# A change to a kernel

A Trainium2 kernel in raw Bass. Each change is traced through the code before it is run; then its result is given, and at the end why.

## The inputs

From the reference program:

~~~python
kernel_name = 'mk_seq_preln_d1_jaxref_r4_333e51'
~~~

The reference program's inputs, by name, type and shape:

~~~text
L0_attn_u: float32 [8, 1024, 256]
L0_attn_W_in: float32 [2088, 256]
L0_attn_conv_w: float32 [544, 1, 4]
L0_attn_conv_b: float32 [544]
L0_attn_dt_bias: float32 [8]
L0_attn_A_log: float32 [8]
L0_attn_D_param: float32 [8]
L0_attn_ln_gamma: float32 [512]
L0_attn_ln_beta: float32 [512]
L0_attn_W_gate: float32 [512, 512]
L0_attn_b_gate: float32 [512]
L0_attn_W_out: float32 [256, 1024]
L0_ffn_W_fc: float32 [1024, 256]
L0_ffn_ln_w: float32 [1024]
L0_ffn_ln_b: float32 [1024]
L0_ffn_W_proj: float32 [256, 1024]
~~~

## The kernel

This version passes the check below.

~~~python
from contextlib import ExitStack
import numpy as np
import concourse.bass as bass
import concourse.mybir as mybir
from concourse.alu_op_type import AluOpType as ALU
P = 128
T = 512
NBLK = 16
NCH = 4
DM = 256
DI = 512
SW = 64.0
SMALL = {}
_at = 0
for _n, _w in (("dtb", 8), ("alog", 8), ("dcol", 4), ("lng", 4), ("lnb", 4), ("bg", 4), ("cw", 20), ("cb", 5),
               ("lnw", 8), ("lnbf", 8)):
    SMALL[_n] = (_at, _at + _w)
    _at += _w
NSMALL = _at
class Engine:
    def __init__(self, sem):
        self.sem = sem
        self.count = 0
        self.queue = []
        self.met = {}
    def wait(self, *tokens):
        for t in tokens:
            if t is None:
                continue
            if isinstance(t, list):
                self.wait(*t)
                continue
            sem, value = t
            if self.met.get(id(sem), 0) >= value:
                continue
            self.met[id(sem)] = value
            self.queue.append(lambda e, sem=sem, value=value: e.wait_ge(sem, value))
    def do(self, waits, name, *args, **kw):
        self.wait(*waits)
        self.count += 1
        sem = self.sem
        method = {
            "matmul": lambda e: e.matmul(*args, **kw), "transpose": lambda e: e.transpose(*args, **kw),
            "activation": lambda e: e.activation(*args, **kw),
            "tensor_tensor": lambda e: e.tensor_tensor(*args, **kw),
            "tensor_scalar": lambda e: e.tensor_scalar(*args, **kw),
            "scalar_tensor_tensor": lambda e: e.scalar_tensor_tensor(*args, **kw),
            "tensor_copy": lambda e: e.tensor_copy(*args, **kw), "memset": lambda e: e.memset(*args, **kw),
            "bn_stats": lambda e: e.bn_stats(*args, **kw), "bn_aggr": lambda e: e.bn_aggr(*args, **kw),
        }[name]
        self.queue.append(lambda e: method(e).then_inc(sem, 1))
        return (sem, self.count)
    def quiet(self, name, *args, **kw):
        if name == "matmul":
            self.queue.append(lambda e: e.matmul(*args, **kw))
        else:
            self.queue.append(lambda e: e.transpose(*args, **kw))
    def dma(self, waits, sem, value, out, in_):
        self.wait(*waits)
        self.queue.append(lambda e: e.dma_start(out, in_).then_inc(sem, 16))
        return (sem, value)
def build(nc, x_d, small_d, const_d, win_d, wg_d, wout_d, wfc_d, wpj_d, out_d):
    f32 = mybir.dt.float32
    f16 = mybir.dt.float16
    ACT = mybir.ActivationFunctionType
    ctx = ExitStack()
    with ctx:
        def sb(name, shape, dt=f32):
            return ctx.enter_context(nc.sbuf_tensor(name, shape, dt))
        def sem(name):
            return ctx.enter_context(nc.semaphore(name))
        PE, V, A, G, SP = (Engine(sem(n)) for n in ("s_pe", "s_dve", "s_act", "s_pool", "s_sp"))
        s_x = [sem(f"s_x{n}") for n in range(3)]
        s_o = [sem(f"s_o{n}") for n in range(2)]
        s_w = [sem(f"s_w{n}") for n in range(7)]
        small = sb("small", [P, NSMALL])
        const = sb("const", [P, 5 * P])
        ident, maskf, smask = const[:, 0:P], const[:, P:2 * P], const[:, 3 * P:4 * P]
        rep = const[0:16, 4 * P:5 * P]
        ul = sb("ul", [P, 2, P], f16)
        upto, after = ul[:, 0, :], ul[:, 1, :]
        def sm(n):
            return small[:, SMALL[n][0]:SMALL[n][1]]
        NIN = 1024 + 512 + 48 + 8
        XS0, BC0, DT0 = 1024, 1536, 1584
        win = sb("win", [P, 2, 2, NIN], f16)
        wg = sb("wg", [P, 2, 4, DI], f16)
        wout = sb("wout", [P, 2, 8, DM], f16)
        wfc = sb("wfc", [P, 2, 1024], f16)
        wpj = sb("wpj", [P, 8, DM], f16)
        r0 = sb("r0", [P, DM])
        aneg = sb("aneg", [P, 8])
        bgh = sb("bgh", [P, 4])
        cws = sb("cws", [P, 5, 4])
        gam = sb("gam", [P, 4])
        x = sb("x", [P, 3, NCH, DM])
        x2 = sb("x2", [P, 2, NCH, DM])
        xn = sb("xn", [P, NCH, DM])
        xnT = sb("xnT", [P, 2, 2, T], f16)
        x3T = sb("x3T", [P, 2, 2, T], f16)
        cat = sb("cat", [P, 2, 2, 4, T], f16)
        caty = sb("caty", [P, 2, 4, T], f16)
        xbuf = sb("xbuf", [P, 5, T + 3])
        cv = sb("cv", [P, 2, 5, T])
        ct = sb("ct", [16, T])
        sz = sb("sz", [P, 2, T])
        Xd = sb("Xd", [P, NCH, T])
        EM = sb("EM", [P, 8, P])
        rh = sb("rh", [P, 2, 8, P], f16)
        ec = sb("ec", [P, T])
        dec = sb("dec", [P, NCH])
        BE = sb("BE", [P, NCH, 8, 16])
        yT = sb("yT", [P, 4, T])
        yhl = sb("yhl", [P, 2, 4, T], f16)
        th = sb("th", [P, T])
        gy = th
        h = sb("h", [P, NCH, 1024])
        hT = sb("hT", [P, 2, 8, T], f16)
        st1 = sb("st1", [P, NCH, 6])
        mv1 = sb("mv1", [P, NCH, 2])
        rs1 = sb("rs1", [P, NCH])
        st3 = sb("st3", [P, NCH, 6])
        mv3 = sb("mv3", [P, NCH, 2])
        rs3 = sb("rs3", [P, NCH])
        sty = sb("sty", [P, NCH, 6])
        mvy = sb("mvy", [P, NCH, 2])
        rsy = sb("rsy", [P, NCH])
        sth = sb("sth", [P, NCH, 2, 6])
        mvh = sb("mvh", [P, NCH, 2])
        rsh = sb("rsh", [P, NCH])
        u = sb("u", [P, 2, NCH, 8])
        dtt = sb("dtt", [P, 6, NCH, 8])
        ahl = sb("ahl", [P, 2, NCH, 8], f16)
        arep = th[:, :].bitcast(f16).rearrange("p (q c e n) -> p q c e n", q=2, c=NCH, e=8)
        esuf = sb("esuf", [P, NCH, 8])
        Gm = sb("Gm", [P, 2, P])
        ones = Gm[:, 0, :]
        S = sb("S", [P, 3, P])
        banks = [ctx.enter_context(nc.psum_tensor(f"bank{n}", [P, T], f32)) for n in range(8)]
        free = [(b, None) for b in banks]
        def take():
            return free.pop(0)
        def give(bank, token):
            free.append((bank, token))
        dn = {}
        dn["halo_src"] = V.do([], "memset", xbuf[:, 4, :], 0.0)
        x_v = x_d.rearrange("b (i c p) d -> (b i) p c d", c=NCH, p=P)
        out_v = out_d.rearrange("b (i c p) d -> (b i) p c d", c=NCH, p=P)
        def load_x(i):
            return SP.dma([dn.get(("x_read", i - 3))], s_x[i % 3], 16 * (i // 3 + 1), x[:, i % 3, :, :], x_v[i])
        dn["x", 0] = load_x(0)
        tc = SP.dma([], s_w[0], 16, const[:, :], const_d)
        ts = SP.dma([], s_w[1], 16, small[:, :], small_d)
        wst = h[:, :, :].rearrange("p c f -> p (c f)")[:, 0:2 * NIN].rearrange("p (k n) -> p k n", k=2)
        for k in range(2):
            wsrc = win_d[k * P:(k + 1) * P, :]
            for n, (a, b, o) in enumerate(((0, 1024, 0), (1536, 2048, XS0), (2048, 2064, BC0), (2064, 2080, BC0 + 32),
                                           (2080, 2088, DT0))):
                tw = SP.dma([], s_w[2], 16 * (5 * k + n + 1), wst[:, k, o:o + b - a], wsrc[:, a:b])
        wgs, wos = yT[:, :, :], Xd[:, :, :].rearrange("p c t -> p (c t)").rearrange("p (k n) -> p k n", k=8)
        hTf = hT[:, :, :, :].rearrange("p a f t -> p (a f t)").bitcast(f32)
        wfs, wps = hTf[:, 0:2048], hTf[:, 2048:4096]
        twg = SP.dma([], s_w[3], 16, wgs, wg_d.rearrange("(k p) n -> p k n", p=P))
        two = SP.dma([], s_w[4], 16, wos, wout_d.rearrange("(k p) n -> p k n", p=P))
        twf = SP.dma([], s_w[5], 16, wfs.rearrange("p (k n) -> p k n", k=2), wfc_d.rearrange("(k p) n -> p k n", p=P))
        twp = SP.dma([], s_w[6], 16, wps.rearrange("p (k n) -> p k n", k=8), wpj_d.rearrange("(k p) n -> p k n", p=P))
        pad = V.do([], "memset", wst[:, :, BC0 + 16:BC0 + 32], 0.0)
        t_ones = V.do([], "memset", ones, 1.0)
        t_ul = V.do([tc], "tensor_copy", ul[:, :, :], const[:, P:3 * P].rearrange("p (a b) -> p a b", a=2))
        t_cw = V.do([ts], "tensor_scalar", cws[:, :, :], sm("cw").rearrange("p (j k) -> p j k", j=5), 1.0 / SW, None,
                    ALU.mult)
        t_bg = V.do([ts], "tensor_scalar", bgh[:, :], sm("bg"), 0.5, None, ALU.mult)
        a = A.do([tw, pad, ts, tc], "activation", win[:, 0, :, :], wst, ACT.Copy, scale=SW)
        t_win = V.do([a, tw], "scalar_tensor_tensor", win[:, 1, :, :].rearrange("p k n -> p (k n)"),
                     wst.rearrange("p k n -> p (k n)"), SW, win[:, 0, :, :].rearrange("p k n -> p (k n)"),
                     ALU.mult, ALU.subtract)
        dn["h_free"] = t_win
        a = A.do([ts], "activation", aneg[:, :], sm("alog"), ACT.Exp)
        t_an = V.do([a], "tensor_scalar", aneg[:, :], aneg[:, :], -1.0, None, ALU.mult)
        def prep_rest():
            a1 = A.do([twg], "activation", wg[:, 0, :, :], wgs, ACT.Copy, scale=SW)
            dn["wg"] = V.do([a1], "scalar_tensor_tensor", wg[:, 1, :, :].rearrange("p k n -> p (k n)"),
                            wgs.rearrange("p k n -> p (k n)"), SW, wg[:, 0, :, :].rearrange("p k n -> p (k n)"),
                            ALU.mult, ALU.subtract)
            for half, s in ((0, SW), (1, SW / 2)):
                k0 = 4 * half
                a1 = A.do([two], "activation", wout[:, 0, k0:k0 + 4, :], wos[:, k0:k0 + 4, :], ACT.Copy, scale=s)
                dn["wout"] = V.do([a1], "scalar_tensor_tensor",
                                  wout[:, 1, k0:k0 + 4, :].rearrange("p k n -> p (k n)"),
                                  wos[:, k0:k0 + 4, :].rearrange("p k n -> p (k n)"), s,
                                  wout[:, 0, k0:k0 + 4, :].rearrange("p k n -> p (k n)"), ALU.mult, ALU.subtract)
            yield 0
            habs = h[:, 0:2, :].rearrange("p c f -> p (c f)")
            hab2 = h[:, 2:4, :].rearrange("p c f -> p (c f)")
            a1 = A.do([twf, t_win], "activation", habs, wfs, ACT.Abs, accum_out=gam[:, 0:1])
            a2 = A.do([twp], "activation", hab2, wps, ACT.Abs, accum_out=gam[:, 1:2])
            b, f = take()
            m = PE.do([a1, a2, t_ones, f], "matmul", b[:, 0:2], ones, gam[:, 0:2], start=True, stop=True)
            dn["Gm_read", 0] = m
            v = V.do([m], "tensor_scalar", gam[:, 2:4], b[:, 0:2], 1.0 / 262144.0, 1e-6, ALU.mult, ALU.add)
            v = V.do([v], "tensor_scalar", gam[:, 2:4], gam[:, 2:4], 0.5, None, ALU.mult)
            v = V.do([v], "tensor_scalar", gam[:, 0:2], gam[:, 2:4], -1.0, None, ALU.mult)
            give(b, v)
            yield 0
            neg = h[:, 0:2, :].rearrange("p c f -> p (c f)")
            for n, (src, dst) in enumerate(((wfs, wfc[:, :, :].rearrange("p k n -> p (k n)")),
                                            (wps, wpj[:, :, :].rearrange("p k n -> p (k n)")))):
                below = V.do([v, a2], "tensor_scalar", neg, src, gam[:, n:n + 1], None, ALU.is_lt)
                v = V.do([below], "scalar_tensor_tensor", dst, src, gam[:, 2 + n:3 + n], neg, ALU.is_gt, ALU.subtract)
                yield 0
            dn["wq"] = v
            bhl = hT[:, :, 0:2, :].rearrange("p a f t -> p a (f t)").rearrange("p a (k m) -> p a k m", k=8)
            bsrc = sm("lnbf").unsqueeze(2).broadcast_to([P, 8, P])
            v1 = V.do([v], "tensor_copy", bhl[:, 0], bsrc)
            v2 = V.do([v1], "tensor_tensor", bhl[:, 1], bsrc, bhl[:, 0], ALU.subtract)
            b, f = take()
            PE.wait(v1, v2, f)
            for k in range(8):
                for part in range(2):
                    m = PE.do([], "matmul", b[:, 0:DM], bhl[:, part, k, :], wpj[:, k, :],
                              start=(k == 0 and part == 0), stop=(k == 7 and part == 1))
            dn["r0"] = V.do([m], "tensor_copy", r0[:, :], b[:, 0:DM])
            give(b, dn["r0"])
            dn["hT_read"] = m
            dn["h_free"] = v
            yield 0
        mhalf = sb("mhalf", [P, NCH])
        t_mh = V.do([], "memset", mhalf[:, :], -0.5)
        def rsqrt(waits, dst, var):
            v = V.do(waits, "tensor_scalar", dst, var, 1e-5, None, ALU.add)
            return G.do([v, t_mh], "tensor_tensor", dst, dst, mhalf[:, 0:dst.shape[1]], ALU.pow)
        def ln_T(src, src_t, st, mv, rs, dst, key, i):
            for c in range(NCH):
                b1 = V.do([src_t], "bn_stats", st[:, c, :], src[:, c, :])
            for c in range(NCH):
                b2 = V.do([b1], "bn_aggr", mv[:, c, :], st[:, c, :])
            r = rsqrt([b2], rs[:, :], mv[:, :, 1])
            yield 0
            n = [V.do([r, dn.get("xn_read")], "tensor_scalar", xn[:, c, :], src[:, c, :], mv[:, c, 0:1],
                      rs[:, c:c + 1], ALU.subtract, ALU.mult) for c in range(NCH)]
            dn[key, "norm", i] = n[-1]
            for k in range(2):
                b, f = take()
                PE.wait(f, tc)
                for c in range(NCH):
                    m = PE.do([n[c]], "transpose", b[:, c * P:(c + 1) * P], xn[:, c, k * P:(k + 1) * P], ident)
                a = A.do([m, dn.get((key, "read", i - 1))], "activation", dst[:, 0, k, :], b[:, :], ACT.Copy)
                v = V.do([a], "tensor_tensor", dst[:, 1, k, :], b[:, :], dst[:, 0, k, :], ALU.subtract)
                give(b, v)
            dn["xn_read"] = m
            dn[key, i] = v
            yield 0.88
        def three(b_ap, lhs, rhs, waits, ks):
            PE.wait(*waits)
            seq = [(k, q) for k in ks for q in ((0, 0), (0, 1), (1, 0))]
            for n, (k, (p, q)) in enumerate(seq):
                if n + 1 < len(seq):
                    PE.quiet("matmul", b_ap, lhs(p, k), rhs(q, k), start=(n == 0), stop=False)
                else:
                    m = PE.do([], "matmul", b_ap, lhs(p, k), rhs(q, k), start=False, stop=True)
            return m
        def gen_a(i):
            if i + 1 < NBLK:
                dn["x", i + 1] = load_x(i + 1)
            yield from ln_T(x[:, i % 3], dn["x", i], st1, mv1, rs1, xnT, "xnT", i)
            ready = dn["xnT", i]
            def fm(col, width, b):
                return three(b[0:width, :], lambda p, k: win[:, p, k, col:col + width], lambda q, k: xnT[:, q, k, :],
                             [ready, t_win, free_t], range(2))
            b, free_t = take()
            for c in range(NCH):
                m = three(b[:, 8 * c:8 * c + 8], lambda p, k: xnT[:, p, k, c * P:(c + 1) * P],
                          lambda q, k: win[:, q, k, DT0:DT0 + 8], [ready, t_win, free_t], range(2))
            dn["u", i] = V.do([m, dn.get(("u_read", i - 2))], "scalar_tensor_tensor", u[:, i % 2, :, :],
                              b[:, 0:32].rearrange("p (c e) -> p c e", c=NCH), 1.0 / SW,
                              sm("dtb").unsqueeze(1).broadcast_to([P, NCH, 8]), ALU.mult, ALU.add)
            give(b, dn["u", i])
            yield 0.7
            if i % 2 == 0:
                halo = V.do([dn.get("halo_src")], "memset", xbuf[:, :, 0:3], 0.0)
            else:
                halo = V.do([dn["halo_src"]], "tensor_copy", xbuf[:, :, 0:3], xbuf[:, :, T:T + 3])
            cs = cv[:, i % 2]
            cfree = dn.get(("cv_read", i - 2))
            for j in (4, 0, 1, 2, 3):
                w = 48 if j == 4 else P
                b, free_t = take()
                m = fm(BC0 if j == 4 else XS0 + j * P, w, b)
                a1 = A.do([m, halo], "activation", xbuf[0:w, j, 3:T + 3], b[0:w, :], ACT.Copy)
                a2 = A.do([cfree, t_cw], "activation", cs[0:w, j, :], b[0:w, :], ACT.Identity,
                          scale=cws[0:w, j, 3:4], bias=sm("cb")[0:w, j:j + 1])
                give(b, a2)
                v = a2
                for k in (2, 1, 0):
                    v = V.do([a1, v], "scalar_tensor_tensor", cs[0:w, j, :], xbuf[0:w, j, k:k + T],
                             cws[0:w, j, k:k + 1], cs[0:w, j, :], ALU.mult, ALU.add)
                if j == 4:
                    dn["conv4", i] = v
                yield 1.3
            dn["halo_src"] = v
            A.wait(dn["conv4", i])
            A.do([], "activation", cs[0:16, 4, :], cs[0:16, 4, :], ACT.Silu)
            for g in range(2):
                dn["xs", i] = A.do([v], "activation", cs[:, 2 * g:2 * g + 2, :], cs[:, 2 * g:2 * g + 2, :], ACT.Silu)
            yield 0
            for j in range(4):
                b, free_t = take()
                m = fm(j * P, P, b)
                a = A.do([m, dn.get(("sz_read", j % 2))], "activation", sz[:, j % 2, :], b[:, :], ACT.Silu, scale=1.0 / SW)
                give(b, a)
                yield 1.3
                b, free_t = take()
                m = fm(DI + j * P, P, b)
                v = V.do([m, a], "scalar_tensor_tensor", sz[:, j % 2, :], b[:, :], 1.0 / SW, sz[:, j % 2, :],
                         ALU.mult, ALU.mult)
                give(b, v)
                a = A.do([v, dn.get(("cat_read", i - 2))], "activation", cat[:, i % 2, 0, j, :], sz[:, j % 2, :], ACT.Copy)
                dn["sz_read", j % 2] = G.do([a, dn.get(("cat_read", i - 2))], "tensor_tensor", cat[:, i % 2, 1, j, :], sz[:, j % 2, :], cat[:, i % 2, 0, j, :],
                                     ALU.subtract)
                yield 1.3
            dn["xnT", "read", i] = m
            dn["cat", i] = dn["sz_read", 1]
        def gen_b(i):
            cs = cv[:, i % 2]
            ui = u[:, i % 2]
            e_, w_, l_, dt, a_, d_ = (dtt[:, n] for n in range(6))
            v0 = V.do([dn["u", i], dn.get("dt_read")], "scalar_tensor_tensor", e_, ui, -1.0, ui, ALU.mult, ALU.min)
            t_ct = A.do([dn["conv4", i], dn.get("ct_read")], "activation", ct[:, :], cs[32:48, 4, :], ACT.Silu)
            A.queue.append(lambda e: e.preload_act_table_set("natural_log_exp_and_others"))
            a0 = A.do([v0], "activation", e_, e_, ACT.Exp)
            v1 = V.do([a0], "tensor_scalar", w_, e_, 1.0, None, ALU.add)
            v2 = V.do([v1], "scalar_tensor_tensor", d_, w_, 1.0, e_, ALU.subtract, ALU.subtract)
            a1 = A.do([v1], "activation", l_, w_, ACT.Ln)
            v3 = V.do([a1], "scalar_tensor_tensor", dt, ui, 0.0, l_, ALU.max, ALU.add)
            dn["u_read", i] = v3
            t_dt = V.do([v3, v2], "tensor_tensor", dt, dt, d_, ALU.subtract)
            v4 = V.do([t_dt, t_an], "tensor_tensor", a_, dt, aneg[:, :].unsqueeze(1).broadcast_to([P, NCH, 8]),
                      ALU.mult)
            v5 = V.do([v4, dn.get("ahl_read")], "tensor_copy", ahl[:, 0], a_)
            t_a = V.do([v5], "tensor_tensor", ahl[:, 1], a_, ahl[:, 0], ALU.subtract)
            v6 = V.do([t_a, dn.get("gy_read")], "tensor_copy", arep[:, 0], ahl[:, 0].unsqueeze(3).broadcast_to([P, NCH, 8, 16]))
            v7 = V.do([], "tensor_copy", arep[:, 1], ahl[:, 1].unsqueeze(3).broadcast_to([P, NCH, 8, 16]))
            def seg(c):
                for q in range(2):
                    t = G.do([t_a, dn.get("rh_read"), t_ul], "tensor_tensor", rh[:, q],
                             ahl[:, q, c, :].unsqueeze(2).broadcast_to([P, 8, P]),
                             upto.unsqueeze(1).broadcast_to([P, 8, P]), ALU.mult)
                dn["rh", i, c] = t
            seg(0)
            yield 0
            b, f = take()
            PE.wait(v7, f, t_ul)
            for c in range(NCH):
                for q in range(2):
                    m = PE.do([], "matmul", b[:, c * P:(c + 1) * P], arep[:, q, c, :, :], upto,
                              start=(q == 0), stop=(q == 1))
            t_ec = A.do([m, dn.get("ec_read")], "activation", ec[:, :], b[:, :], ACT.Exp)
            give(b, t_ec)
            b, f = take()
            PE.wait(f)
            for q in range(2):
                m = PE.do([t_a], "matmul", b[:, 0:32], after, ahl[:, q].rearrange("p c e -> p (c e)"),
                          start=(q == 0), stop=(q == 1))
            t_es = A.do([m, dn.get("esuf_read")], "activation", esuf[:, :, :].rearrange("p c e -> p (c e)"),
                        b[:, 0:32], ACT.Exp)
            give(b, t_es)
            yield 0.5
            for j in range(4):
                t_xd = A.do([dn["xs", i], dn.get("yT_read")], "activation", yT[:, j, :], cs[:, j, :], ACT.Copy,
                            scale=sm("dcol")[:, j:j + 1])
            b, f = take()
            m = PE.do([t_ct, dn["xs", i], f], "matmul", b[:, :], rep, ct[:, :], start=True, stop=True)
            t_dc = V.do([t_ec], "tensor_copy", dec[:, :], ec[:, :].rearrange("p (c t) -> p c t", c=NCH)[:, :, P - 1])
            t_ce = V.do([m, t_dc], "tensor_tensor", ec[:, :], b[:, :], ec[:, :], ALU.mult)
            give(b, t_ce)
            b, f = take()
            PE.wait(f)
            for c in range(NCH):
                m = PE.do([], "transpose", b[:, 16 * c:16 * c + 16], cs[0:16, 4, c * P:(c + 1) * P],
                          ident[0:16, 0:16])
            t_be = V.do([m, t_es, dn.get("BE_read")], "tensor_tensor", BE[:, :, :, :],
                        b[:, 0:64].rearrange("p (c n) -> p c n", c=NCH).unsqueeze(2).broadcast_to([P, NCH, 8, 16]),
                        esuf[:, :, :].unsqueeze(3).broadcast_to([P, NCH, 8, 16]), ALU.mult)
            dn["esuf_read"] = t_be
            give(b, t_be)
            yield 1.2
            bu, fu = take()
            PE.wait(fu)
            for c in range(NCH):
                cc = slice(c * P, (c + 1) * P)
                first = i % 2 == 0 and c == 0
                b, f = take()
                m = PE.do([f], "matmul", b[:, 0:P], cs[0:16, 4, cc], ct[:, cc], start=True, stop=True)
                t_g = V.do([m, dn.get(("Gm_read", c % 2))], "tensor_tensor", Gm[:, c % 2, :], b[:, 0:P], maskf,
                           ALU.mult)
                give(b, t_g)
                b, f = take()
                PE.wait(f)
                for j in range(4):
                    m = PE.do([], "transpose", b[:, j * P:(j + 1) * P], cs[:, j, cc], ident)
                t_X = V.do([m, t_dt, dn.get("Xd_read"), dn.get("wout")], "tensor_tensor",
                           Xd[:, c, :].rearrange("p (e q) -> p e q", e=8), b[:, :].rearrange("p (e q) -> p e q", e=8),
                           dt[:, c, :].unsqueeze(2).broadcast_to([P, 8, 64]), ALU.mult)
                give(b, t_X)
                yield 0.7
                for half in range(2):
                    b, f = take()
                    PE.wait(f, dn["rh", i, c])
                    for q in range(2):
                        m = PE.do([], "matmul", b[:, :], after,
                                  rh[:, q, 4 * half:4 * half + 4, :].rearrange("p e t -> p (e t)"),
                                  start=(q == 0), stop=(q == 1))
                    t_E = A.do([m, dn.get("EM_read")], "activation",
                               EM[:, 4 * half:4 * half + 4, :].rearrange("p e t -> p (e t)"), b[:, :], ACT.Exp)
                    give(b, t_E)
                dn["rh_read"] = m
                if c + 1 < NCH:
                    seg(c + 1)
                else:
                    dn["ahl_read"] = dn["rh", i, c]
                t_M = V.do([t_E, t_g], "tensor_tensor", EM[:, :, :], EM[:, :, :],
                           Gm[:, c % 2, :].unsqueeze(1).broadcast_to([P, 8, P]), ALU.mult)
                dn["Gm_read", c % 2] = t_M
                yield 0.9
                for j in range(4):
                    m = PE.do([t_X, t_be], "matmul", bu[32 * j:32 * j + 32, cc],
                              BE[:, c, 2 * j:2 * j + 2, :].rearrange("p e n -> p (e n)"), Xd[:, c, j * P:(j + 1) * P],
                              start=True, stop=True)
                so, sn = dn.get("slot", 0), (dn.get("slot", 0) + 1) % 3
                dn["slot"] = sn
                if first:
                    v = V.do([m, dn.get(("S_read", sn)), tc], "tensor_tensor", S[:, sn, :], bu[:, cc], smask, ALU.mult)
                else:
                    v = V.do([m, dn.get(("S_read", sn)), dn["S"], t_ce], "scalar_tensor_tensor", S[:, sn, :],
                             S[:, so, :], dec[:, c:c + 1], bu[:, cc], ALU.mult, ALU.add)
                    v = V.do([v], "tensor_tensor", S[:, sn, :], S[:, sn, :], smask, ALU.mult)
                s_old = dn.get("S")
                dn["S"] = v
                if c == NCH - 1:
                    give(bu, v)
                    dn["BE_read"] = m
                yield 0.3
                b, f = take()
                PE.wait(f, t_M, t_ce)
                off = None
                for j in range(4):
                    for e in range(2):
                        m = PE.do([], "matmul", b[64 * e:64 * e + 64, j * P:(j + 1) * P],
                                  Xd[:, c, j * P + 64 * e:j * P + 64 * e + 64], EM[:, 2 * j + e, :],
                                  start=True, stop=first, skip_group_check=True)
                    if not first:
                        m = off = PE.do([s_old, off], "matmul", b[:, j * P:(j + 1) * P], S[32 * j:32 * j + 32, so, :],
                                  ec[32 * j:32 * j + 32, cc], start=False, stop=True, skip_group_check=True)
                dn["EM_read"] = m
                dn["S_read", so] = m
                t_y = V.do([m, t_xd], "tensor_tensor", yT[:, :, cc], yT[:, :, cc],
                           b[:, :].rearrange("p (j t) -> p j t", j=4), ALU.add)
                give(b, t_y)
                yield 1.4
                b, f = take()
                PE.wait(f)
                for j in range(4):
                    mt = PE.do([t_y], "transpose", b[:, j * P:(j + 1) * P], yT[:, j, cc], ident)
                v = V.do([mt], "bn_stats", sty[:, c, :], b[:, :])
                v = V.do([v], "bn_aggr", mvy[:, c, :], sty[:, c, :])
                v = rsqrt([v], rsy[:, c:c + 1], mvy[:, c, 1:2])
                t_n = V.do([v], "tensor_scalar", Xd[:, c, :], b[:, :], mvy[:, c, 0:1], rsy[:, c:c + 1],
                           ALU.subtract, ALU.mult)
                give(b, t_n)
                yield 0.45
            dn["ec_read"] = m
            dn["cv_read", i] = [m, t_xd]
            dn["ct_read"] = m
            dn["dt_read"] = t_X
            for j in range(4):
                b, f = take()
                PE.wait(f, t_n)
                for c in range(NCH):
                    m = PE.do([], "transpose", b[:, c * P:(c + 1) * P], Xd[:, c, j * P:(j + 1) * P], ident)
                a = A.do([m, mt], "activation", yT[:, j, :], b[:, :], ACT.Identity, scale=sm("lng")[:, j:j + 1],
                         bias=sm("lnb")[:, j:j + 1])
                give(b, a)
                a = A.do([a, dn.get("yhl_read")], "activation", yhl[:, 0, j, :], yT[:, j, :], ACT.Copy)
                t_yl = G.do([a, dn.get("yhl_read")], "tensor_tensor", yhl[:, 1, j, :], yT[:, j, :], yhl[:, 0, j, :], ALU.subtract)
                yield 0.45
            dn["Xd_read"] = m
            for g in range(4):
                b, f = take()
                m = three(b[:, :], lambda p, k: wg[:, p, k, g * P:(g + 1) * P], lambda q, k: yhl[:, q, k, :],
                          [f, t_yl, dn["wg"]], range(4))
                a = A.do([m, dn.get("gy_read"), t_bg], "activation", th[:, :], b[:, :], ACT.Tanh, scale=0.5 / SW,
                         bias=bgh[:, g:g + 1])
                give(b, a)
                v = V.do([a, t_yl], "scalar_tensor_tensor", gy[:, :], th[:, :], 1.0, yT[:, g, :],
                         ALU.add, ALU.mult)
                a = A.do([v, dn.get("caty_read")], "activation", caty[:, 0, g, :], gy[:, :], ACT.Copy)
                t_gl = G.do([a, dn.get("caty_read")], "tensor_tensor", caty[:, 1, g, :], gy[:, :], caty[:, 0, g, :], ALU.subtract)
                dn["gy_read"] = t_gl
                yield 2.6
            dn["yT_read"] = [v, t_yl]
            dn["yhl_read"] = m
            for g in range(2):
                b, f = take()
                for c in (2 * g, 2 * g + 1):
                    def lhs(p, k):
                        t = cat[:, i % 2, p, k, :] if k < 4 else caty[:, p, k - 4, :]
                        return t[:, c * P:(c + 1) * P]
                    m = three(b[:, (c % 2) * DM:(c % 2 + 1) * DM], lhs, lambda q, k: wout[:, q, k, :],
                              [f, t_gl, dn["cat", i], dn["wout"]], range(8))
                    yield 2.6
                v = V.do([m, dn["x", i], dn.get(("x2_read", i - 2))], "scalar_tensor_tensor",
                         x2[:, i % 2, 2 * g:2 * g + 2, :].rearrange("p c d -> p (c d)"), b[:, :], 1.0 / SW,
                         x[:, i % 3, 2 * g:2 * g + 2, :].rearrange("p c d -> p (c d)"), ALU.mult, ALU.add)
                give(b, v)
            dn["cat_read", i] = m
            dn["caty_read"] = m
            dn["x_read", i] = v
            dn["x2", i] = v
            yield 0
        def gen_c(i):
            xi = x2[:, i % 2]
            yield from ln_T(xi, dn["x2", i], st3, mv3, rs3, x3T, "x3T", i)
            t_r = [G.do([dn["x3T", "norm", i], dn["r0"]], "tensor_tensor", xi[:, 2 * g:2 * g + 2, :],
                        xi[:, 2 * g:2 * g + 2, :], r0[:, :].unsqueeze(1).broadcast_to([P, 2, DM]), ALU.add)
                   for g in range(2)]
            t_h = []
            for c in range(NCH):
                for n in range(2):
                    b, f = take()
                    PE.wait(f, dn["x3T", i], dn["wq"])
                    for k in range(2):
                        for p in range(2):
                            m = PE.do([], "matmul", b[:, :], x3T[:, p, k, c * P:(c + 1) * P],
                                      wfc[:, k, n * T:(n + 1) * T], start=(k == 0 and p == 0), stop=(k == 1 and p == 1))
                    a = A.do([m, dn["h_free"]], "activation", h[:, c, n * T:(n + 1) * T], b[:, :], ACT.Gelu)
                    give(b, a)
                    v = V.do([a], "bn_stats", sth[:, c, n, :], h[:, c, n * T:(n + 1) * T])
                    yield 0.9
                v = V.do([v], "bn_aggr", mvh[:, c, :], sth[:, c, :, :].rearrange("p n s -> p (n s)"))
                v = rsqrt([v], rsh[:, c:c + 1], mvh[:, c, 1:2])
                t_h.append(V.do([v], "tensor_scalar", h[:, c, :], h[:, c, :], mvh[:, c, 0:1], rsh[:, c:c + 1],
                                ALU.subtract, ALU.mult))
            dn["x3T", "read", i] = m
            for k in range(8):
                b, f = take()
                PE.wait(f)
                for c in range(NCH):
                    m = PE.do([t_h[c]], "transpose", b[:, c * P:(c + 1) * P], h[:, c, k * P:(k + 1) * P], ident)
                a = A.do([m, dn["hT_read"]], "activation", hT[:, 0, k, :], b[:, :], ACT.Copy,
                         scale=sm("lnw")[:, k:k + 1])
                v = V.do([a], "scalar_tensor_tensor", hT[:, 1, k, :], b[:, :], sm("lnw")[:, k:k + 1], hT[:, 0, k, :],
                         ALU.mult, ALU.subtract)
                give(b, v)
                yield 0.45
            dn["h_free"] = m
            for g in range(2):
                b, f = take()
                PE.wait(f, v)
                for c in (2 * g, 2 * g + 1):
                    for k in range(8):
                        for p in range(2):
                            m = PE.do([], "matmul", b[:, (c % 2) * DM:(c % 2 + 1) * DM],
                                      hT[:, p, k, c * P:(c + 1) * P], wpj[:, k, :], start=(k == 0 and p == 0),
                                      stop=(k == 7 and p == 1))
                    yield 1.75
                vo = V.do([m, t_r[g]], "tensor_tensor", xi[:, 2 * g:2 * g + 2, :].rearrange("p c d -> p (c d)"),
                          b[:, :], xi[:, 2 * g:2 * g + 2, :].rearrange("p c d -> p (c d)"), ALU.add)
                give(b, vo)
            dn["hT_read"] = m
            dn["x2_read", i] = SP.dma([vo], s_o[i % 2], 16 * (i // 2 + 1), out_v[i], xi)
            yield 0
        def run(gens):
            live = [[0.0, total, g] for total, g in gens]
            while live:
                at = min(live, key=lambda s: s[0] / s[1])
                try:
                    at[0] += next(at[2]) + 0.05
                except StopIteration:
                    live.remove(at)
        run([(20.0, gen_a(0)), (1.0, prep_rest())])
        for i in range(NBLK + 1):
            gens = []
            if i < NBLK:
                gens.append((40.0, gen_b(i)))
            if i + 1 < NBLK:
                gens.append((20.0, gen_a(i + 1)))
            if i >= 1:
                gens.append((18.0, gen_c(i - 1)))
            run(gens)
        SP.wait(dn["x2_read", NBLK - 2], dn["x2_read", NBLK - 1])
        block = ctx.enter_context(nc.Block())
        @block.sync
        def _(eng):
            for q in SP.queue:
                q(eng)
        @block.gpsimd
        def _(eng):
            for q in G.queue:
                q(eng)
        @block.scalar
        def _(eng):
            for q in A.queue:
                q(eng)
        @block.vector
        def _(eng):
            for q in V.queue:
                q(eng)
        @block.tensor
        def _(eng):
            for q in PE.queue:
                q(eng)
def kernel(**inputs):
    import concourse.bacc as bacc
    from concourse.bass_utils import run_bass_kernel_spmd
    g = {n: np.asarray(v) for n, v in inputs.items()}
    f = np.float32
    def cols(v, k):
        return np.ascontiguousarray(v.reshape(k, P).T)
    def spread(v):
        return np.broadcast_to(v, (P, v.shape[0]))
    cw = np.zeros((P, 5, 4), f)
    cb = np.zeros((P, 5), f)
    w, bias = g["L0_attn_conv_w"][:, 0, :], g["L0_attn_conv_b"]
    for j in range(4):
        cw[:, j, :] = w[j * P:(j + 1) * P]
        cb[:, j] = bias[j * P:(j + 1) * P]
    cw[0:16, 4], cw[32:48, 4] = w[512:528], w[528:544]
    cb[0:16, 4], cb[32:48, 4] = bias[512:528], bias[528:544]
    small = np.concatenate([
        spread(g["L0_attn_dt_bias"]), spread(g["L0_attn_A_log"]), cols(np.repeat(g["L0_attn_D_param"], 64), 4),
        cols(g["L0_attn_ln_gamma"], 4), cols(g["L0_attn_ln_beta"], 4), cols(g["L0_attn_b_gate"], 4),
        cw.reshape(P, 20), cb, cols(g["L0_ffn_ln_w"], 8), cols(g["L0_ffn_ln_b"], 8)], axis=1)
    r = np.arange(P)
    const = np.concatenate([
        np.eye(P, dtype=f), (r[:, None] <= r[None, :]).astype(f), (r[:, None] > r[None, :]).astype(f),
        ((r[:, None] // 16) % 2 == r[None, :] // 64).astype(f), (r[:, None] == r[None, :] % 16).astype(f)], axis=1)
    arrays = {
        "x": g["L0_attn_u"], "small": np.ascontiguousarray(small), "consts": const,
        "win": np.ascontiguousarray(g["L0_attn_W_in"].T), "wg": np.ascontiguousarray(g["L0_attn_W_gate"].T),
        "wout": np.ascontiguousarray(g["L0_attn_W_out"].T), "wfc": np.ascontiguousarray(g["L0_ffn_W_fc"].T),
        "wpj": np.ascontiguousarray(g["L0_ffn_W_proj"].T),
    }
    nc = bacc.Bacc("TRN2", target_bir_lowering=False, num_devices=1)
    args = [nc.dram_tensor("in_" + n, v.shape, mybir.dt.from_np(v.dtype), kind="ExternalInput").ap()
            for n, v in arrays.items()]
    out = nc.dram_tensor("out_y", (8, 1024, DM), mybir.dt.float32, kind="ExternalOutput").ap()
    build(nc, *args, out)
    res = run_bass_kernel_spmd(nc, [{"in_" + n: v for n, v in arrays.items()}], core_ids=[0])
    return res.results[0]["out_y"]
~~~

## The check

Each version is built for the chip and then run in the instruction-level simulator with its race detector on. The run must end, and the outputs must be finite and agree with the reference within bounds. A version can fail by a data race, a semaphore race, a deadlock, NaN or inf, wrong values, a read of memory that it has not written, or a refusal by the build. The simulator fills memory that was never written with NaN and refuses most reads of bytes that still belong to an earlier tile.

## Change 1, to the kernel above

~~~diff
--- before.py
+++ after.py
@@ -70,7 +70,8 @@
         def sem(name):
             return ctx.enter_context(nc.semaphore(name))
         PE, V, A, G, SP = (Engine(sem(n)) for n in ("s_pe", "s_dve", "s_act", "s_pool", "s_sp"))
-        s_x = [sem(f"s_x{n}") for n in range(3)]
+        s_x = [sem(f"s_x{n}") for n in range(2)]
+        s_r = [sem(f"s_r{n}") for n in range(2)]
         s_o = [sem(f"s_o{n}") for n in range(2)]
         s_w = [sem(f"s_w{n}") for n in range(7)]
         small = sb("small", [P, NSMALL])
@@ -93,7 +94,7 @@
         bgh = sb("bgh", [P, 4])
         cws = sb("cws", [P, 5, 4])
         gam = sb("gam", [P, 4])
-        x = sb("x", [P, 3, NCH, DM])
+        x = sb("x", [P, 2, NCH, DM])
         x2 = sb("x2", [P, 2, NCH, DM])
         xn = sb("xn", [P, NCH, DM])
         xnT = sb("xnT", [P, 2, 2, T], f16)
@@ -105,7 +106,7 @@
         ct = sb("ct", [16, T])
         sz = sb("sz", [P, 2, T])
         Xd = sb("Xd", [P, NCH, T])
-        EM = sb("EM", [P, 8, P])
+        EM = sb("EM", [P, 2, 8, P])
         rh = sb("rh", [P, 2, 8, P], f16)
         ec = sb("ec", [P, T])
         dec = sb("dec", [P, NCH])
@@ -147,7 +148,7 @@
         x_v = x_d.rearrange("b (i c p) d -> (b i) p c d", c=NCH, p=P)
         out_v = out_d.rearrange("b (i c p) d -> (b i) p c d", c=NCH, p=P)
         def load_x(i):
-            return SP.dma([dn.get(("x_read", i - 3))], s_x[i % 3], 16 * (i // 3 + 1), x[:, i % 3, :, :], x_v[i])
+            return SP.dma([dn.get(("xnT", "norm", i - 2))], s_x[i % 2], 16 * (i // 2 + 1), x[:, i % 2, :, :], x_v[i])
         dn["x", 0] = load_x(0)
         tc = SP.dma([], s_w[0], 16, const[:, :], const_d)
         ts = SP.dma([], s_w[1], 16, small[:, :], small_d)
@@ -262,7 +263,7 @@
         def gen_a(i):
             if i + 1 < NBLK:
                 dn["x", i + 1] = load_x(i + 1)
-            yield from ln_T(x[:, i % 3], dn["x", i], st1, mv1, rs1, xnT, "xnT", i)
+            yield from ln_T(x[:, i % 2], dn["x", i], st1, mv1, rs1, xnT, "xnT", i)
             ready = dn["xnT", i]
             def fm(col, width, b):
                 return three(b[0:width, :], lambda p, k: win[:, p, k, col:col + width], lambda q, k: xnT[:, q, k, :],
@@ -323,6 +324,7 @@
         def gen_b(i):
             cs = cv[:, i % 2]
             ui = u[:, i % 2]
+            t_res = SP.dma([dn.get(("x2_read", i - 2))], s_r[i % 2], 16 * (i // 2 + 1), x2[:, i % 2, :, :], x_v[i])
             e_, w_, l_, dt, a_, d_ = (dtt[:, n] for n in range(6))
             v0 = V.do([dn["u", i], dn.get("dt_read")], "scalar_tensor_tensor", e_, ui, -1.0, ui, ALU.mult, ALU.min)
             t_ct = A.do([dn["conv4", i], dn.get("ct_read")], "activation", ct[:, :], cs[32:48, 4, :], ACT.Silu)
@@ -386,22 +388,26 @@
             yield 1.2
             bu, fu = take()
             PE.wait(fu)
-            for c in range(NCH):
-                cc = slice(c * P, (c + 1) * P)
-                first = i % 2 == 0 and c == 0
+            t_g, t_X, t_M, t_U, t_y, mts = {}, {}, {}, {}, {}, {}
+            state = {}
+            def chunk(c):
+                return slice(c * P, (c + 1) * P)
+            def mix(c):
+                cc, em = chunk(c), EM[:, c % 2]
                 b, f = take()
                 m = PE.do([f], "matmul", b[:, 0:P], cs[0:16, 4, cc], ct[:, cc], start=True, stop=True)
-                t_g = V.do([m, dn.get(("Gm_read", c % 2))], "tensor_tensor", Gm[:, c % 2, :], b[:, 0:P], maskf,
-                           ALU.mult)
-                give(b, t_g)
+                t_g[c] = V.do([m, dn.get(("Gm_read", c % 2))], "tensor_tensor", Gm[:, c % 2, :], b[:, 0:P], maskf,
+                              ALU.mult)
+                give(b, t_g[c])
                 b, f = take()
                 PE.wait(f)
                 for j in range(4):
                     m = PE.do([], "transpose", b[:, j * P:(j + 1) * P], cs[:, j, cc], ident)
-                t_X = V.do([m, t_dt, dn.get("Xd_read"), dn.get("wout")], "tensor_tensor",
-                           Xd[:, c, :].rearrange("p (e q) -> p e q", e=8), b[:, :].rearrange("p (e q) -> p e q", e=8),
-                           dt[:, c, :].unsqueeze(2).broadcast_to([P, 8, 64]), ALU.mult)
-                give(b, t_X)
+                t_X[c] = V.do([m, t_dt, dn.get("Xd_read"), dn.get("wout")], "tensor_tensor",
+                              Xd[:, c, :].rearrange("p (e q) -> p e q", e=8),
+                              b[:, :].rearrange("p (e q) -> p e q", e=8),
+                              dt[:, c, :].unsqueeze(2).broadcast_to([P, 8, 64]), ALU.mult)
+                give(b, t_X[c])
                 yield 0.7
                 for half in range(2):
                     b, f = take()
@@ -410,29 +416,34 @@
                         m = PE.do([], "matmul", b[:, :], after,
                                   rh[:, q, 4 * half:4 * half + 4, :].rearrange("p e t -> p (e t)"),
                                   start=(q == 0), stop=(q == 1))
-                    t_E = A.do([m, dn.get("EM_read")], "activation",
-                               EM[:, 4 * half:4 * half + 4, :].rearrange("p e t -> p (e t)"), b[:, :], ACT.Exp)
+                    t_E = A.do([m, dn.get(("EM_read", c % 2))], "activation",
+                               em[:, 4 * half:4 * half + 4, :].rearrange("p e t -> p (e t)"), b[:, :], ACT.Exp)
                     give(b, t_E)
                 dn["rh_read"] = m
                 if c + 1 < NCH:
                     seg(c + 1)
                 else:
                     dn["ahl_read"] = dn["rh", i, c]
-                t_M = V.do([t_E, t_g], "tensor_tensor", EM[:, :, :], EM[:, :, :],
-                           Gm[:, c % 2, :].unsqueeze(1).broadcast_to([P, 8, P]), ALU.mult)
-                dn["Gm_read", c % 2] = t_M
+                t_M[c] = V.do([t_E, t_g[c]], "tensor_tensor", em, em,
+                              Gm[:, c % 2, :].unsqueeze(1).broadcast_to([P, 8, P]), ALU.mult)
+                dn["Gm_read", c % 2] = t_M[c]
                 yield 0.9
+            def scan(c):
+                cc, em = chunk(c), EM[:, c % 2]
+                first = i % 2 == 0 and c == 0
                 for j in range(4):
-                    m = PE.do([t_X, t_be], "matmul", bu[32 * j:32 * j + 32, cc],
+                    m = PE.do([t_X[c], t_be, state.get("u")], "matmul", bu[32 * j:32 * j + 32, cc],
                               BE[:, c, 2 * j:2 * j + 2, :].rearrange("p e n -> p (e n)"), Xd[:, c, j * P:(j + 1) * P],
                               start=True, stop=True)
                 so, sn = dn.get("slot", 0), (dn.get("slot", 0) + 1) % 3
                 dn["slot"] = sn
                 if first:
                     v = V.do([m, dn.get(("S_read", sn)), tc], "tensor_tensor", S[:, sn, :], bu[:, cc], smask, ALU.mult)
+                    state["u"] = v
                 else:
                     v = V.do([m, dn.get(("S_read", sn)), dn["S"], t_ce], "scalar_tensor_tensor", S[:, sn, :],
                              S[:, so, :], dec[:, c:c + 1], bu[:, cc], ALU.mult, ALU.add)
+                    state["u"] = v
                     v = V.do([v], "tensor_tensor", S[:, sn, :], S[:, sn, :], smask, ALU.mult)
                 s_old = dn.get("S")
                 dn["S"] = v
@@ -441,37 +452,45 @@
                     dn["BE_read"] = m
                 yield 0.3
                 b, f = take()
-                PE.wait(f, t_M, t_ce)
+                PE.wait(f, t_M[c], t_ce)
                 off = None
                 for j in range(4):
                     for e in range(2):
                         m = PE.do([], "matmul", b[64 * e:64 * e + 64, j * P:(j + 1) * P],
-                                  Xd[:, c, j * P + 64 * e:j * P + 64 * e + 64], EM[:, 2 * j + e, :],
+                                  Xd[:, c, j * P + 64 * e:j * P + 64 * e + 64], em[:, 2 * j + e, :],
                                   start=True, stop=first, skip_group_check=True)
                     if not first:
                         m = off = PE.do([s_old, off], "matmul", b[:, j * P:(j + 1) * P], S[32 * j:32 * j + 32, so, :],
-                                  ec[32 * j:32 * j + 32, cc], start=False, stop=True, skip_group_check=True)
-                dn["EM_read"] = m
+                                        ec[32 * j:32 * j + 32, cc], start=False, stop=True, skip_group_check=True)
+                dn["EM_read", c % 2] = m
                 dn["S_read", so] = m
-                t_y = V.do([m, t_xd], "tensor_tensor", yT[:, :, cc], yT[:, :, cc],
-                           b[:, :].rearrange("p (j t) -> p j t", j=4), ALU.add)
-                give(b, t_y)
+                t_y[c] = V.do([m, t_xd], "tensor_tensor", yT[:, :, cc], yT[:, :, cc],
+                              b[:, :].rearrange("p (j t) -> p j t", j=4), ALU.add)
+                give(b, t_y[c])
+                state["m"] = m
                 yield 1.4
+            def norm(c):
+                cc = chunk(c)
                 b, f = take()
                 PE.wait(f)
                 for j in range(4):
-                    mt = PE.do([t_y], "transpose", b[:, j * P:(j + 1) * P], yT[:, j, cc], ident)
+                    mt = PE.do([t_y[c]], "transpose", b[:, j * P:(j + 1) * P], yT[:, j, cc], ident)
                 v = V.do([mt], "bn_stats", sty[:, c, :], b[:, :])
                 v = V.do([v], "bn_aggr", mvy[:, c, :], sty[:, c, :])
                 v = rsqrt([v], rsy[:, c:c + 1], mvy[:, c, 1:2])
-                t_n = V.do([v], "tensor_scalar", Xd[:, c, :], b[:, :], mvy[:, c, 0:1], rsy[:, c:c + 1],
-                           ALU.subtract, ALU.mult)
-                give(b, t_n)
+                state["n"] = V.do([v], "tensor_scalar", Xd[:, c, :], b[:, :], mvy[:, c, 0:1], rsy[:, c:c + 1],
+                                  ALU.subtract, ALU.mult)
+                give(b, state["n"])
+                state["mt"] = mt
                 yield 0.45
+            for step in (mix(0), mix(1), scan(0), mix(2), scan(1), norm(0), mix(3), scan(2), norm(1), scan(3), norm(2),
+                         norm(3)):
+                yield from step
+            m, t_n, mt = state["m"], state["n"], state["mt"]
             dn["ec_read"] = m
             dn["cv_read", i] = [m, t_xd]
             dn["ct_read"] = m
-            dn["dt_read"] = t_X
+            dn["dt_read"] = t_X[NCH - 1]
             for j in range(4):
                 b, f = take()
                 PE.wait(f, t_n)
@@ -508,13 +527,12 @@
                     m = three(b[:, (c % 2) * DM:(c % 2 + 1) * DM], lhs, lambda q, k: wout[:, q, k, :],
                               [f, t_gl, dn["cat", i], dn["wout"]], range(8))
                     yield 2.6
-                v = V.do([m, dn["x", i], dn.get(("x2_read", i - 2))], "scalar_tensor_tensor",
+                v = V.do([m, t_res], "scalar_tensor_tensor",
                          x2[:, i % 2, 2 * g:2 * g + 2, :].rearrange("p c d -> p (c d)"), b[:, :], 1.0 / SW,
-                         x[:, i % 3, 2 * g:2 * g + 2, :].rearrange("p c d -> p (c d)"), ALU.mult, ALU.add)
+                         x2[:, i % 2, 2 * g:2 * g + 2, :].rearrange("p c d -> p (c d)"), ALU.mult, ALU.add)
                 give(b, v)
             dn["cat_read", i] = m
             dn["caty_read"] = m
-            dn["x_read", i] = v
             dn["x2", i] = v
             yield 0
         def gen_c(i):
~~~

### Trace

1. The diff, hunk by hunk.
   - Semaphores: `s_x` goes from three to two, and `s_r` (two) is new.
   - `x` goes from 3 slots to 2.
   - `EM` gains a leading index of 2.
   - `load_x` now waits on `("xnT", "norm", i - 2)` and uses slot and semaphore `i % 2`.
   - `gen_a` reads `x[:, i % 2]`.
   - `gen_b` gains `t_res`, a DMA of `x_v[i]` into `x2[:, i % 2]`.
   - The chunk loop is cut into `mix`, `scan` and `norm`, run in an interleaved order, with tokens held in dicts and a new `state["u"]` wait before the `bu` matmuls.
   - The residual add reads `x2` in place, and `x_read` is gone.

2. Space. `x` loses one slot of 4·256·4 = 4096 bytes per partition. `EM` gains 8·128·4 = 4096 bytes. The net change is zero.

3. The `x` slots. `gen_a(i)` calls `load_x(i+1)`, which waits on norm `i-1`.
   - That key is stored by `dn[key, "norm", i] = n[-1]` with key `"xnT"` in `gen_a(i-1)`, which has run to its end by then.
   - Trips: x0 goes to slot 0 with value 16, x1 to slot 1 with 16, x2 to slot 0 with 32 after norm 0, and x15 to slot 1 with 128 after norm 13.
   - Does anything else still read the slot? Only bn_stats and the normalise read it. All sit on VectorE, and `n[-1]` is the highest count among them. The transposes read `xn`. The old late reader, the residual add, now reads `x2`.
   - The second load on `s_x[0]` follows norm 0, which itself followed the wait for 16, so no wait can be met by the wrong increments.

4. The residual DMA. `t_res` waits on `("x2_read", i - 2)`. Is that key present, or does `dn.get` return None and drop the order?
   - `gen_c(i-2)` runs in trip `i-1` of the outer loop, and `run(gens)` drains it before trip `i` creates `gen_b(i)`. For i = 2 the key from `gen_c(0)`, run in trip 1, exists. For i = 0 and 1 there is no earlier user of the slot, and `x2` is not a staging buffer.
   - The token is the full value of `s_o[(i-2) % 2]`: 16 for i = 2 and 112 for i = 15 (out 13). The Trainium skill's DMA page requires exactly this: a completion wait on the issuing engine, since queue order alone does not order two DMAs.
   - Are all other readers and writers of that slot finished by then? The output DMA waits `vo`. That follows `t_r[g]` on GpSimd, and the VectorE reads in `ln_T` come earlier on VectorE. Yes.

5. Consumers of `t_res`. The add waits `[m, t_res]`, then reads and writes the same range of `x2` elementwise.
   - `s_r[i % 2]` takes values 16·(i//2+1). The DMA for i+2 is issued after out i, which follows the add that waited for `t_res` i. The semaphore is ordered.
   - Each next out DMA on `s_o[i % 2]` also follows the sync engine's own wait. The closing waits on outs 14 and 15 remain.

6. Can the sync queue now deadlock? Trip i queues `t_res(i)`, then `load_x(i+2)` from `gen_a(i+1)`, then out `i-1`.
   - `t_res(i)` blocks until out `i-2` lands. Out `i-2` needs only work emitted in earlier trips, and x(i+1) was queued earlier.
   - More generally, every token names an instruction already emitted, and each queue runs in emission order, so a cycle cannot form. The bodies of `mix`, `scan` and `norm` run only when `yield from step` iterates them, so their `dn` lookups happen in that same order.

7. Order of the steps: mix0, mix1, scan0, mix2, scan1, norm0, mix3, scan2, norm1, scan3, norm2, norm3. Testing `EM`:
   - mix(2) writes half 0 and waits `("EM_read", 0)`, set by scan(0), already emitted. mix(3) waits scan(1).
   - mix(0) and mix(1) of the next block wait scan(2) and scan(3).
   - The in-place `t_M[c]` waits the second `t_E`, which covers both halves by count. scan waits `t_M[c]`.
   
   `Gm` half c%2 is rewritten by `t_g[c]` after `t_M[c-2]`.

8. `rh` has one buffer. `seg(c+1)` inside mix(c) waits `rh_read`, the last matmul of mix(c). mix(c+1) waits `dn["rh", i, c+1]`. With two mixes in a row the chain is still strict. `ahl_read` is set in mix(3) to the token of seg(3).

9. `bu` is now the risky bank: scan(c) writes columns of chunk c while VectorE may still read chunk c-1 from the same bank. The Trainium skill's PSUM page says disjoint columns of one bank × quadrant still collide.
   - The matmuls wait `[t_X[c], t_be, state.get("u")]`, and `state["u"]` is the op that reads `bu` in both branches: the masked copy when `first`, otherwise the `scalar_tensor_tensor`. The following mask op reads only `S` and `smask`.
   - At c = 0 `u` is None, but `PE.wait(fu)` stands earlier on the same queue.
   - `give(bu, v)` at c = 3 uses the mask op, later still. The bank is closed.

10. `Xd[:, c]`: `t_X[c]` writes it, and scan(c) reads it in both its `bu` and `b` matmuls. norm(c) rewrites it after `t_y[c]`, the transposes and the rsqrt, hence after scan(c). The next block's `t_X` waits `Xd_read`, the final transposes.

11. `S` over three slots. Scan number k reads slot k%3 and writes (k+1)%3. The last PE reader of the target slot is scan k-2, recorded in `S_read`. Scans are emitted 0, 1, 2, 3, so `dn["slot"]` and `dn["S"]` advance in the original order. `s_old` is taken before `dn["S"]` is replaced, and the chained `off` waits that separate row tiles in one bank are intact.

12. The scan's output bank. Each j column group gets start=True matmuls, then its start=False accumulation before the next j. No other group enters that bank before `give(b, t_y[c])`, so the clear by a later start touches only finished columns. After the last `off`, the following PE work takes another bank and waits its token.

13. Tokens leaving the loop.
   - `state["m"]` is last set by scan(3). mix(3), the last reader of `ct` and of `cs` on PE, precedes scan(3) on that queue, and the Trainium skill says matmuls complete in program order. So `ec_read`, `ct_read` and `cv_read` cover their readers.
   - `state["n"]` and `state["mt"]` come from norm(3), the last norm emitted. The activation into `yT[:, j, :]` therefore waits for every transpose that reads `yT`, and `PE.wait(f, t_n)` covers all four `Xd` chunks.
   - `dt_read` uses `t_X[NCH - 1]`. No leftover line uses the dicts as tokens, and `t_U` is unused.

14. Banks held. `bu` is the only bank `gen_b` keeps over these yields. Each `mix`, `scan` and `norm` gives its bank back before yielding, so `free` does not run dry through the reorder.

15. Python scope and operands. `m`, `b`, `f`, `v`, `off` and `mt` are locals of each inner function. `t_be`, `t_ce`, `t_xd` and `bu` are bound in `gen_b` before the steps run. `em = EM[:, c % 2]` is a [P, 8, P] view sliced as `cs` is from `cv`, with all starts at partition 0. The residual DMA has shape [128, 4, 256] on both sides.

16. Weighing. No access was found without an order, and the arithmetic per chunk is unchanged, with the residual still an exact copy of the input. The riskiest new access is the `bu` write beside VectorE's read, closed by `state.get("u")`. Next is the DMA into `x2`, closed by the wait on `("x2_read", i - 2)`. The forecast is that the version passes.

Verdict before the run: it passes the check (chance of passing: 92 in 100).

### Result

The version passed the check.

## Why change 1 passed

A near version failed with a data race:

~~~text
PsumBankConflict: PSUM bank conflict (core 0): PE WRITE(bank0) and the earlier DVE READ(bank0) both use PSUM bank 0, partitions 0-31, and nothing orders them: the earlier instruction is DVE instruction #98 and engine PE is only synchronized with DVE instructions through #96.
Prior Instruction I-3631 : DVE TensorTensor wait:S[s_pe]>=92 out=[dt.float32@S_set+128:[[384, 128], [1, 128]]] in=[dt.float32@bank0_set:[[512, 128], [1, 128]], dt.float32@const_set+384:[[640, 128], [1, 128]]] op=AluOpType.mult  update:S[s_dve]++1
[cut]
~~~

From that version to this one:

~~~diff
--- before.py
+++ after.py
@@ -433,5 +433,5 @@
                 first = i % 2 == 0 and c == 0
                 for j in range(4):
-                    m = PE.do([t_X[c], t_be], "matmul", bu[32 * j:32 * j + 32, cc],
+                    m = PE.do([t_X[c], t_be, state.get("u")], "matmul", bu[32 * j:32 * j + 32, cc],
                               BE[:, c, 2 * j:2 * j + 2, :].rearrange("p e n -> p (e n)"), Xd[:, c, j * P:(j + 1) * P],
                               start=True, stop=True)
@@ -440,7 +440,9 @@
                 if first:
                     v = V.do([m, dn.get(("S_read", sn)), tc], "tensor_tensor", S[:, sn, :], bu[:, cc], smask, ALU.mult)
+                    state["u"] = v
                 else:
                     v = V.do([m, dn.get(("S_read", sn)), dn["S"], t_ce], "scalar_tensor_tensor", S[:, sn, :],
                              S[:, so, :], dec[:, c:c + 1], bu[:, cc], ALU.mult, ALU.add)
+                    state["u"] = v
                     v = V.do([v], "tensor_tensor", S[:, sn, :], S[:, sn, :], smask, ALU.mult)
                 s_old = dn.get("S")
~~~

The tightest place is bank `bu`, which all four `scan` calls share. `scan(1)` writes columns 128 to 255 while VectorE may still be reading columns 0 to 127. The Trainium skill's PSUM page says two engines on one bank × 32-partition quadrant collide even at disjoint columns, and the message applies the same rule.

In the kernel before the change, PE reached the next chunk's `bu` matmuls only after `PE.do([t_y], "transpose", ...)`. `t_y` is a later DVE instruction than the read of `bu`, so that wait covered the read. The new order puts `mix(2)` between `scan(0)` and `scan(1)` and moves that transpose into `norm(0)`, after `scan(1)`. The tokens `t_X[1]` and `t_be` both precede the read.

The near version shows the gap: DVE #98 multiplies bank0 by the mask at `const_set+384`, which is the `first` branch, and PE is synchronized only through #96. The PE instruction is not printed; it is likely `scan(1)`'s matmul for j = 0, on partitions 0-31.

Here `state["u"] = v` stores the read's token in both branches, and `state.get("u")` makes the next scan's matmuls wait for it. `PE.wait(fu)` covers c = 0. The simulator pass settles nothing about the chip.

The trace in hindsight. The forecast was right. Step 9 decided it: it names the shared bank, finds the token in both branches and handles c = 0 through `PE.wait(fu)`. The near version's message confirms that this wait is needed. Step 9 did not say which old waits had been lost, namely the `t_y` transposes that now come after the next scan, and the next chunk's `t_X`, which used to follow the read on VectorE and is now emitted before it.

Recounted: 4096 bytes per partition both ways in step 2, value 128 for x15 in step 3, and 112 for out 13 in step 4 all hold.

The pass settles the doubts over queue order in step 6, for the simulator only, and over banks running dry in step 14. No step rested on left-out lines.

To carry over. When a loop body is split and its parts are interleaved, check each PSUM bank held across parts for a wait that existed only through the old order, here the `t_y` transposes. Disjoint columns of one bank × 32-partition quadrant still need an order, such as a token, from the reader to the next TensorE write.
